# Gated cross-attention followed by a gated top-two mixture-of-experts feed-forward

A Trainium2 kernel in raw Bass, and a series of changes to it. Each change is traced through the code, then its result is given.

The kernel takes eight batches of 512 tokens through layer norm, four-head cross-attention and a gated residual, then routes each token to two experts. In each batch the tensor, scalar and vector engines walk sixteen attention units and thread the projection, output and routing steps of neighbouring batches, numbered in PRE, POST and BOTH, between them. Operands are split into high and low parts, and products accumulate in PSUM banks. Scattered rows then go through the expert layers in tiles of 256 and are added back into acc_rows in DRAM. Only semaphores order the five instruction streams: each finished step counts up a semaphore and its consumers wait for an absolute count.

## The inputs

The reference program's inputs, by name, type and shape:

~~~text
x: float32 [8, 512, 256]
ctx_768: float32 [8, 512, 192]
g_xattn: float32 [1]
g_ffn: float32 [1]
L0_xattn_Wq: float32 [256, 256]
L0_xattn_Wk: float32 [256, 192]
L0_xattn_Wv: float32 [256, 192]
L0_xattn_Wo: float32 [256, 256]
L0_xattn_bo: float32 [256]
L0_ffn_router_ln_scale: float32 [256]
L0_ffn_router_ln_bias: float32 [256]
L0_ffn_router_w: float32 [8, 256]
L0_ffn_router_b: float32 [8]
L0_ffn_expert_ln_scale: float32 [8, 256]
L0_ffn_expert_ln_bias: float32 [8, 256]
L0_ffn_w1: float32 [8, 1024, 256]
L0_ffn_b1: float32 [8, 1024]
L0_ffn_w2: float32 [8, 256, 1024]
L0_ffn_b2: float32 [8, 256]
~~~

## The kernel

This version passes the check below. Parts that the changes do not touch are left out, as marked.

~~~python
from contextlib import ExitStack
import concourse.bass as bass
from concourse import mybir
ALU = mybir.AluOpType
ACT = mybir.ActivationFunctionType
AX = mybir.AxisListType
F32 = mybir.dt.float32
F16 = mybir.dt.float16
I32 = mybir.dt.int32
P = 128
W_SCALE = 64.0
LN_EPS, LN2_EPS = 1e-5, 1e-6
FAR_BELOW = -3.0e38
TILE = 256
ROW_EXTRA = 4
COL_TOKEN, COL_G2, COL_DG, COL_E1 = range(4)
def build(nc, x, ctxT, g_xattn, g_ffn, WqT, WkT, WvT, WoT, bo, rls, rlb, rwT, rb, els, elb, w1T, b1, w2T, b2, out):
    B, S, D = x.shape
    DKV = ctxT.shape[1]
    E, _, H = w1T.shape
    HEADS, HD = 4, D // 4
    T = B * S
    NT_TOK = S // P
    DC = D // P
    KVP = DKV // 2
    HC = H // P
    NT = (2 * T) // TILE + E - 1
    REGION = T + TILE
    ROW = D + ROW_EXTRA
    UNITS = NT_TOK * HEADS
    QSCALE = float(HD) ** -0.5
# ... lines 32 to 37 left out
    rows_dram = nc.dram_tensor("expert_rows", (E * REGION + TILE, ROW), F32, kind="Internal").ap()
    acc_dram = nc.dram_tensor("acc_rows", (T + TILE, D), F32, kind="Internal").ap()
    acc_v = acc_dram[0:T, :].rearrange("(b j p) d -> b p j d", p=P, j=NT_TOK)
    def bc(ap1, n):
        return ap1.rearrange("(a d) -> a d", a=1).to_broadcast([n, ap1.shape[0]])
    with ExitStack() as stack:
        def sb(name, shape, dt=F32):
            return stack.enter_context(nc.sbuf_tensor(name, shape, dt))
        def sem(name):
            return stack.enter_context(nc.semaphore(name))
# ... lines 48 to 52 left out
        def take(n_bytes, dt=F32):
            at = used[0]
            used[0] += n_bytes
            assert used[0] <= E * HC * D * 4
            v = arena[:, at // 4:(at + n_bytes) // 4]
            return v if dt is F32 else v.bitcast(dt)
        def heads_of():
            return take(HEADS * S * 2, F16).rearrange("p (h s) -> p h s", h=HEADS)
# ... lines 61 to 138 left out
        psum = stack.enter_context(nc.psum_tensor("psum", [P, 8, 512], F32))
# ... lines 140 to 147 left out
        wqkvo_in = [sem(f"wqkvo_in{i}") for i in range(2)]
        x_loaded, ctx_loaded, xres_loaded = sem("x_loaded"), sem("ctx_loaded"), sem("xres_loaded")
        stage_in = [sem(f"stage_in{i}") for i in range(2)]
        const_pool, const_dve = sem("const_pool"), sem("const_dve")
        gates_done, gates_tanh, rbias_mm, rbias_done = sem("gates_done"), sem("gates_tanh"), sem("rbias_mm"), sem("rbias_done")
        wqkvo_hi, wqkvo_lo = sem("wqkvo_hi"), sem("wqkvo_lo")
        ln_stats, ln_done, ln_step = sem("ln_stats"), sem("ln_done"), sem("ln_step")
        ctx_hi_done, ctx_lo_done = sem("ctx_hi_done"), sem("ctx_lo_done")
        res_ready = sem("res_ready")
        side_mm, side_hi, side_done = sem("side_mm"), sem("side_hi"), sem("side_done")
        score_mm, max_done, exp_done = sem("score_mm"), sem("max_done"), sem("exp_done")
        pT_mm, pT_hi_done, pT_lo_done, pv_mm = sem("pT_mm"), sem("pT_hi_done"), sem("pT_lo_done"), sem("pv_mm")
        on_done = sem("on_done")
        x2_stored = sem("x2_stored")
        z_stats = sem("z_stats")
        z_done, z_step = sem("z_done"), sem("z_step")
        dve, chain = sem("dve"), sem("chain")
        masked, gap_sub, inv_done, gate_step = sem("masked"), sem("gap_sub"), sem("inv_done"), sem("gate_step")
        x_bn, z_bn = sem("x_bn"), sem("z_bn")
        gap_done, gap_exp = sem("gap_done"), sem("gap_exp")
        rows_ready, rows_sent = sem("rows_ready"), sem("rows_sent")
        stage_scaled, stage_hi, stage_lo = sem("stage_scaled"), sem("stage_hi"), sem("stage_lo")
        w2_lo_done = sem("w2_lo_done")
        pads_ready, pads_sent, tables = sem("pads_ready"), sem("pads_sent"), sem("tables")
        rows_in = [sem(f"rows_in{i}") for i in range(2)]
        zT_mm, z_aff_done, z_hi_done, z_lo_done = sem("zT_mm"), sem("z_aff_done"), sem("z_hi_done"), sem("z_lo_done")
        h_mm, gelu_done, h_hi_done, h_lo_done = sem("h_mm"), sem("gelu_done"), sem("h_hi_done"), sem("h_lo_done")
        y_mm, y_done, y_added = sem("y_mm"), sem("y_done"), sem("y_added")
        out_stored = sem("out_stored")
        settled = sem("settled")
        PRE = ["xT0", "xT1", "q0", "q1", "k0", "k1", "v0", "v1"]
        POST = ["oT0", "oT1", "out0", "out1", "zT0", "zT1", "logits", "prefix"]
        BOTH = ["oT0", "oT1", "out0", "out1", "xT0", "xT1", "q0", "q1", "k0", "zT0", "zT1", "k1", "logits", "v0", "v1", "prefix"]
        NO_HI = ("out0", "out1", "logits", "prefix")
        def numbered(names, units, n0, hi0):
            rows, hi = [], hi0
            for i, (name, u) in enumerate(zip(names, units)):
                rows.append((name, u, n0 + i, hi, i % 2))
                hi += name not in NO_HI
            return rows
        FIRST = numbered(PRE, range(8), 0, 0)
        LAST = numbered(POST, range(8), 16 * B - 8, 8 * B + 4 * (B - 1))
        def steps_of(b):
            if isinstance(b, int) and b == 0:
                return numbered(PRE, range(0, UNITS, 2), 8, 8)
            if isinstance(b, int) and b == B - 1:
                return numbered(POST, [BOTH.index(s) for s in POST], b * 16, (b + 1) * 8 + (b - 1) * 4)
            return numbered(BOTH, range(UNITS), b * 16, (b + 1) * 8 + (b - 1) * 4)
        def wait(eng, s, n):
            if not isinstance(n, int) or n > 0:
                eng.wait_ge(s, n)
        def settle(eng):
            eng.sem_inc(settled, 1)
        def over_batches(eng, body):
            body(0, 0)
            with eng.Fori(0, (B - 2) // 2) as i:
                body(i * 2 + 1, 1)
                body(i * 2 + 2, 0)
            body(B - 1, (B - 1) % 2)
        def over_tiles(eng, body):
            body(0, 0)
            with eng.Fori(0, (NT - 3) // 2) as i:
                body(i * 2 + 1, 1)
                body(i * 2 + 2, 0)
        PIECES = E * DC
        SMALL_LOADS = 11
        block = stack.enter_context(nc.Block())
        @block.sync
        def _(sp):
            sp.dma_start(x_in, x_v[0]).then_inc(x_loaded, 16)
            sp.dma_start(ctx_in[0:KVP], ctx_v[0]).then_inc(ctx_loaded, 16)
            sp.dma_start(stage[0][:, 0:512].rearrange("p (c n) -> p c n", c=DC), WqT.rearrange("(c p) n -> p c n", p=P)).then_inc(wqkvo_in[0], 16)
            sp.dma_start(stage[0][:, 512:1024].rearrange("p (c n) -> p c n", c=DC), WoT.rearrange("(c p) n -> p c n", p=P)).then_inc(wqkvo_in[0], 16)
            sp.dma_start(stage[1][0:KVP, 0:512].rearrange("p (c n) -> p c n", c=2), WkT.rearrange("(c p) n -> p c n", p=KVP)).then_inc(wqkvo_in[1], 16)
            sp.dma_start(stage[1][0:KVP, 512:1024].rearrange("p (c n) -> p c n", c=2), WvT.rearrange("(c p) n -> p c n", p=KVP)).then_inc(wqkvo_in[1], 16)
            sp.dma_start(gx[:, :], bc(g_xattn, P)).then_inc(small_in, 16)
            sp.dma_start(gf[:, :], bc(g_ffn, P)).then_inc(small_in, 16)
# ... lines 225 to 237 left out
            def batch(b, par):
                if not (isinstance(b, int) and b == B - 1):
                    wait(sp, ln_done, b + 1)
                    settle(sp)
                    sp.dma_start(x_in, x_v[b + 1] if isinstance(b, int) else x_v[bass.ds(b + 1, 1)].rearrange("a p j d -> (a p) j d")).then_inc(x_loaded, 16)
                    sp.wait_ge(ctx_hi_done, b + 1)
                    sp.wait_ge(ctx_lo_done, b + 1)
                    settle(sp)
                    sp.dma_start(ctx_in[0:KVP], ctx_v[b + 1] if isinstance(b, int) else ctx_v[bass.ds(b + 1, 1)].rearrange("a p c s -> (a p) c s")).then_inc(ctx_loaded, 16)
                for s in range(2):
                    n = b * 2 + s
                    if isinstance(b, int) and b == 0:
                        sp.wait_ge(wqkvo_lo, 4)
                    else:
                        sp.wait_ge(stage_lo, n - 1)
                        settle(sp)
                    sp.dma_start(stage[s][:, :], w1_v[n] if isinstance(b, int) else w1_v[bass.ds(n, 1)].rearrange("a p h -> (a p) h")).then_inc(stage_in[s], 16)
                if not (isinstance(b, int) and b == 0):
                    store_x2(b - 1)
                    sp.wait_ge(z_done, b)
                    settle(sp)
                    sp.wait_ge(x2_stored, 16 * b)
                    settle(sp)
                    sp.dma_start(x2, x_v[b] if isinstance(b, int) else x_v[bass.ds(b, 1)].rearrange("a p j d -> (a p) j d")).then_inc(xres_loaded, 16)
            def store_x2(b):
                sp.wait_ge(z_stats, b + 1)
                settle(sp)
                sp.dma_start(acc_v[b] if isinstance(b, int) else acc_v[bass.ds(b, 1)].rearrange("a p j d -> (a p) j d"), x2).then_inc(x2_stored, 16)
            over_batches(sp, batch)
            for n in range(PIECES):
                sp.wait_ge(stage_lo, PIECES + n - 1)
                sp.dma_start(stage[n % 2][:, :].rearrange("p (c d) -> p c d", d=D), w2_v[n]).then_inc(stage_in[n % 2], 16)
                if n == 1:
                    store_x2(B - 1)
            sp.wait_ge(tables, 2)
            for e in range(E):
                at = sp.value_load(pad_at[0:1, e:e + 1], min_val=e * REGION, max_val=e * REGION + T)
                sp.dma_start(rows_dram[bass.ds(at, TILE), :].rearrange("(s p) n -> p s n", p=P), pad_rows[:, :, :]).then_inc(pads_sent, 16)
            sp.wait_ge(pads_sent, 16 * (2 + E))
            sp.wait_ge(rows_sent, 16 * 2 * NT_TOK * B)
            def load_rows(j, par):
                at = sp.value_load(tile_row[0:1, j:j + 1] if isinstance(j, int) else tile_row[0:1, bass.ds(j, 1)], min_val=0, max_val=E * REGION)
                sp.dma_start(rows_r[par][:, :, :], rows_dram[bass.ds(at, TILE), :].rearrange("(s p) n -> p s n", p=P)).then_inc(rows_in[par], 16)
            load_rows(0, 0)
            load_rows(1, 1)
            def more_rows(j, par):
                sp.wait_ge(zT_mm, j + 1)
                sp.wait_ge(z_lo_done, j + 1)
                settle(sp)
                load_rows(j + 2, par)
            over_tiles(sp, more_rows)
            sp.wait_ge(x2_stored, 16 * B)
            sp.wait_ge(y_added, 16 * 2 * NT)
            sp.dma_start(out_v, acc_dram[0:T, :]).then_inc(out_stored, 16)
            sp.wait_ge(out_stored, 16)
        @block.gpsimd
        def _(pool):
            pool.memset(ident[:, :], 0.0).then_inc(const_pool, 1)
            pool.memset(before[:, :], 1.0).then_inc(const_pool, 1)
            pool.memset(pad_rows[:, :, :], 0.0).then_inc(const_pool, 1)
            pool.memset(half[:, :], -0.5).then_inc(const_pool, 1)
            pool.iota(code_i[:, :, :], pattern=[[0, NT_TOK], [-1, E]], base=E, channel_multiplier=0).then_inc(const_pool, 1)
            pool.iota(region_i[:, :], pattern=[[REGION, E]], base=0, channel_multiplier=0).then_inc(const_pool, 1)
            pool.iota(tok_i[:, :], pattern=[[P, T // P]], base=0, channel_multiplier=1).then_inc(const_pool, 1)
            pool.iota(tile_i[:, :], pattern=[[1, NT]], base=0, channel_multiplier=0).then_inc(const_pool, 1)
            pool.iota(pad_i[:, :], pattern=[[P, 2]], base=T, channel_multiplier=1).then_inc(const_pool, 1)
            pool.wait_ge(const_pool, 9)
            pool.affine_select(out=ident[:, :], in_=ident[:, :], compare_op=ALU.not_equal, fill=1.0, base=0,
                               pattern=[[-1, P]], channel_multiplier=1).then_inc(const_pool, 1)
            pool.affine_select(out=before[:, :], in_=before[:, :], compare_op=ALU.is_gt, fill=0.0, base=0,
                               pattern=[[1, P]], channel_multiplier=-1).then_inc(const_pool, 1)
            def step(s, count, ins):
                ins.then_inc(s, 1)
                pool.wait_ge(s, count)
                settle(pool)
            LN_STEPS, Z_STEPS = 2, 7
            def normalise_x(b):
                pool.wait_ge(ln_stats, b + 1)
                settle(pool)
                c = b * LN_STEPS
                step(ln_step, c + 1, pool.tensor_scalar(rs[:, 0, :], mv[:, 0, :, 1], LN_EPS, None, ALU.add))
                step(ln_step, c + 2, pool.tensor_tensor(rs[:, 1, :], rs[:, 0, :], half[:, :], ALU.pow))
                for j in range(NT_TOK):
                    last = pool.tensor_scalar(xn[:, j, :], x_in[:, j, :], mv[:, 0, j, 0:1], rs[:, 1, j:j + 1], ALU.subtract, ALU.mult)
                last.then_inc(ln_done, 1)
            def ctx_low(b):
                pool.wait_ge(ctx_hi_done, b + 1)
                pool.tensor_tensor(ctx_lo[0:KVP], ctx_in[0:KVP], ctx_hi[0:KVP], ALU.subtract).then_inc(ctx_lo_done, 1)
            def residual(b):
                pool.wait_ge(xres_loaded, 16 * (b + 1))
                pool.tensor_tensor(x2, x2, tanh_bo[:, :].unsqueeze(1).to_broadcast([P, NT_TOK, D]), ALU.add).then_inc(res_ready, 1)
            def normalise_z(b):
                pool.wait_ge(z_stats, b + 1)
                settle(pool)
                c = b * Z_STEPS
                var = mv[:, 1, :, 1]
                step(z_step, c + 1, pool.tensor_scalar(rs[:, 2, :], var, LN_EPS, None, ALU.add))
                step(z_step, c + 2, pool.tensor_tensor(rs[:, 3, :], rs[:, 2, :], half[:, :], ALU.pow))
                step(z_step, c + 3, pool.tensor_tensor(rs[:, 4, :], rs[:, 3, :], rs[:, 3, :], ALU.mult))
                step(z_step, c + 4, pool.tensor_tensor(rs[:, 5, :], rs[:, 4, :], var, ALU.mult))
                step(z_step, c + 5, pool.tensor_scalar(rs[:, 5, :], rs[:, 5, :], LN2_EPS, None, ALU.add))
                step(z_step, c + 6, pool.tensor_tensor(rs[:, 6, :], rs[:, 5, :], half[:, :], ALU.pow))
                step(z_step, c + 7, pool.tensor_tensor(rs[:, 7, :], rs[:, 3, :], rs[:, 6, :], ALU.mult))
                wait(pool, rows_sent, b * 2 * NT_TOK * 16)
                settle(pool)
                for j in range(NT_TOK):
                    last = pool.tensor_scalar(rows_w[:, j, 0:D], x2[:, j, :], mv[:, 1, j, 0:1], rs[:, 7, j:j + 1], ALU.subtract, ALU.mult)
                last.then_inc(z_done, 1)
            def stage_low(n, lo, s):
                pool.wait_ge(stage_hi, n + 1)
                pool.tensor_tensor(lo[0], stage[s][:, :], lo[1], ALU.subtract).then_inc(stage_lo, 1)
            def scatter(b):
                pool.wait_ge(rows_ready, b + 1)
                settle(pool)
                for k in range(2):
                    for j in range(NT_TOK):
                        pool.indirect_dma_start(rows_dram[:, :], bass.IndirectOffsetOnAxis(ap=slot_i[:, k, j:j + 1], axis=0),
                                                rows_w[:, j, :], None).then_inc(rows_sent, 16)
            def w1_piece(t, n):
                return t[:, n * H:(n + 1) * H] if isinstance(n, int) else t[:, bass.ds(n * H, H)]
            pool.wait_ge(gates_done, 1)
            ctx_low(0)
            normalise_x(0)
            residual(0)
            def batch(b, par):
                if not (isinstance(b, int) and b == B - 1):
                    normalise_x(b + 1)
                    ctx_low(b + 1)
                if not (isinstance(b, int) and b == 0):
                    normalise_z(b - 1)
                for s in range(2):
                    n = b * 2 + s
                    stage_low(n, (w1_piece(w1_lo, n), w1_piece(w1_hi, n)), s)
                if not (isinstance(b, int) and b == 0):
                    residual(b)
                    scatter(b - 1)
# ... lines 374 to 380 left out
            def add_rows(j, par):
                pool.wait_ge(y_done, j + 1)
                if not isinstance(j, int) or j > 0:
                    pool.wait_ge(y_added, 32 * j)
                settle(pool)
                for s in range(2):
                    pool.indirect_dma_start(acc_dram[:, :], bass.IndirectOffsetOnAxis(ap=y_idx[par][:, s:s + 1], axis=0),
                                            y_out[par][:, s, :], None, compute_op=ALU.add).then_inc(y_added, 16)
            add_rows(0, 0)
            with pool.Fori(0, (NT - 1) // 2) as i:
                add_rows(i * 2 + 1, 1)
                add_rows(i * 2 + 2, 0)
            pool.wait_ge(y_added, 32 * NT)
        @block.scalar
        def _(act):
# ... lines 396 to 398 left out
            def ctx_high(b):
                act.wait_ge(ctx_loaded, 16 * (b + 1))
                if not (isinstance(b, int) and b == 0):
                    act.wait_ge(side_mm, (b - 1) * 16 if not isinstance(b, int) else max((b - 1) * 16, 8))
                act.activation(ctx_hi[0:KVP], ctx_in[0:KVP], ACT.Copy).then_inc(ctx_hi_done, 1)
            def side_high(name, b, n, m):
                if name in NO_HI:
# ... lines 406 to 409 left out
                if name[:-1] == "xT":
                    act.activation(xT_hi[:, int(name[-1]), :], src, ACT.Copy).then_inc(side_hi, 1)
                elif name[:-1] == "oT":
                    act.activation(oT_hi[:, int(name[-1]), :], src, ACT.Copy).then_inc(side_hi, 1)
                elif name[:-1] == "zT":
                    act.activation(zrT_hi[:, int(name[-1]), :], src, ACT.Copy).then_inc(side_hi, 1)
            def proj_high(name, par, n, m):
                act.wait_ge(side_mm, n + 1)
                c, src = int(name[-1]), bank_m[m]
                if name[0] == "v":
                    act.activation(v_hi[par][:, 2 * c:2 * c + 2, :].rearrange("p j d -> p (j d)"), src, ACT.Copy, scale=1.0 / W_SCALE).then_inc(side_hi, 1)
                    return
                dst, scale = (q_st[par], QSCALE / W_SCALE) if name[0] == "q" else (k_hl[par], 1.0 / W_SCALE)
                act.activation(dst[0:64, 2 * c, :], src[0:64, :], ACT.Copy, scale=scale)
                act.activation(dst[0:64, 2 * c + 1, :], src[64:128, :], ACT.Copy, scale=scale).then_inc(side_hi, 1)
            def side(step, b, par):
                name, _, n, _, m = step
                if name[0] in "qkv":
                    proj_high(name, par, n, m)
                else:
                    side_high(name, b, n, m)
            ctx_high(0)
            for st in FIRST:
                side(st, 0, 0)
            def batch(b, par):
                steps = {s[1]: s for s in steps_of(b)}
                for u in range(UNITS):
                    g, t = b * UNITS + u, u % 2
                    act.wait_ge(max_done, g + 1)
                    wait(act, pT_mm, g - 1)
                    if u % HEADS == 0:
                        wait(act, on_done, b * NT_TOK + u // HEADS - 1)
                    act.activation(prob[t], bank_s[t], ACT.Exp, bias=neg_max[:, t:t + 1],
                                   accum_out=p_sum[:, (u // HEADS) % 2, u % HEADS:u % HEADS + 1]).then_inc(exp_done, 1)
                    act.wait_ge(pT_mm, g + 1)
                    wait(act, pv_mm, g - 1)
                    act.activation(pT_hi[t], bank_t[t], ACT.Copy).then_inc(pT_hi_done, 1)
                    if u in steps:
                        name = steps[u][0]
                        side(steps[u], b - 1 if name in POST else b + 1, 1 - par)
                    if u == 3 and not (isinstance(b, int) and b == B - 1):
                        ctx_high(b + 1)
                    if u == 14 and not (isinstance(b, int) and b == 0):
                        gap(b - 1)
            def gap(b):
                act.wait_ge(gap_done, b + 1)
                act.activation(top[:, 5, :], top[:, 4, :], ACT.Exp).then_inc(gap_exp, 1)
            over_batches(act, batch)
            for n in range(PIECES):
                if n == 0:
                    act.wait_ge(pv_mm, B * UNITS)
                if n < 2 * len(POST) and n % 2 == 0 and n // 2 < 6:
                    side(LAST[n // 2], B - 1, (B - 1) % 2)
                act.wait_ge(stage_in[n % 2], 16 * (PIECES // 2 + n // 2 + 1))
                act.activation(stage[n % 2][:, :], stage[n % 2][:, :], ACT.Copy, scale=W_SCALE).then_inc(stage_scaled, 1)
                act.wait_ge(stage_scaled, PIECES + n + 1)
                act.activation(w2_hi[:, n * H:(n + 1) * H], stage[n % 2][:, :], ACT.Copy).then_inc(stage_hi, 1)
            gap(B - 1)
            act.wait_ge(tables, 2)
            def rows_high(j):
                act.wait_ge(z_aff_done, j + 1)
                act.activation(z_hi[:, :, :], z_aff[:, :, :], ACT.Copy).then_inc(z_hi_done, 1)
            def gelus(j):
                e = act.value_load(tile_expert[0:1, j:j + 1] if isinstance(j, int) else tile_expert[0:1, bass.ds(j, 1)], min_val=0, max_val=E - 1)
                for m in range(HC // 2):
                    act.wait_ge(h_mm, j * 4 + m + 1)
                    wait(act, h_lo_done, (j - 1) * 4 + m + 1)
                    for i in range(2):
                        hc = 2 * m + i
                        last = act.activation(hid[:, m, i * TILE:(i + 1) * TILE], bank_h[m][:, i * TILE:(i + 1) * TILE], ACT.Gelu,
                                              bias=b1_s[:, bass.ds(e * HC + hc, 1)], scale=1.0 / W_SCALE)
                    last.then_inc(gelu_done, 1)
# ... lines 482 to 484 left out
            def tile(j):
                gelus(j + 1)
                rows_high(j + 2)
# ... lines 488 to 491 left out
        def _(pe):
            def products(dst, pairs, start=True, stop=True):
                for i, (a, b_) in enumerate(pairs):
                    last = pe.matmul(dst, a, b_, start=start and i == 0, stop=stop and i == len(pairs) - 1)
                return last
            def three(a_hi, a_lo, b_hi, b_lo):
                return [(a_hi, b_hi), (a_hi, b_lo), (a_lo, b_hi)]
            def side(step, b, par):
                name, _, n, hi, m = step
                dst, c = bank_m[m], int(name[-1]) if name[-1].isdigit() else 0
                wait(pe, side_done, n - 1)
                kind = name.rstrip("01")
                if kind in ("xT", "oT", "zT"):
# ... lines 505 to 507 left out
                    elif kind == "oT":
                        pe.wait_ge(on_done, (b + 1) * NT_TOK)
                        src = o_n[par]
                    else:
                        pe.wait_ge(z_done, b + 1)
                        src = rows_w
                    for j in range(NT_TOK):
# ... lines 515 to 561 left out
            def scores(g, u, par):
                t, h, j = u % 2, u % HEADS, u // HEADS
                wait(pe, exp_done, g - 1)
                q = q_st[par][:, h, j * P:(j + 1) * P]
                products(bank_s[t], [(q, k_hl[par][:, h, :]), (q, k_lh[par][:, h, :])]).then_inc(score_mm, 1)
            def turn(g, u):
                t = u % 2
                pe.wait_ge(exp_done, g + 1)
                wait(pe, pT_lo_done, g - 1)
                for k in range(S // P):
                    last = pe.transpose(bank_t[t][:, k * P:(k + 1) * P], prob[t][:, k * P:(k + 1) * P], ident[:, :])
                last.then_inc(pT_mm, 1)
            def weigh(g, u, par, b):
                t, h, j = u % 2, u % HEADS, u // HEADS
                if h == 0:
                    wait(pe, on_done, b * NT_TOK + j - 1)
                pe.wait_ge(pT_lo_done, g + 1)
                cols, pairs = slice(h * HD, (h + 1) * HD), []
# ... lines 580 to 582 left out
                products(bank_o[j % 2][:, cols], pairs).then_inc(pv_mm, 1)
            pe.wait_ge(const_pool, 11)
            pe.wait_ge(const_dve, 1)
            for k in range(DC):
# ... lines 587 to 594 left out
            def batch(b, par):
                steps = {s[1]: s for s in steps_of(b)}
                for u in range(UNITS):
                    g = b * UNITS + u
                    last_batch = isinstance(b, int) and b == B - 1
                    if u < UNITS - 1:
                        scores(g + 1, u + 1, par)
                    elif not last_batch:
                        k1 = [s for s in steps_of(b) if s[0] == "k1"][0]
                        pe.wait_ge(side_done, k1[2] + 1)
                        scores(g + 1, 0, 1 - par)
                    if u > 0:
                        weigh(g - 1, u - 1, par, b)
                    elif not (isinstance(b, int) and b == 0):
                        weigh(g - 1, UNITS - 1, 1 - par, b - 1)
                    turn(g, u)
                    if u in steps:
                        name = steps[u][0]
                        side(steps[u], b - 1 if name in POST else b + 1, 1 - par)
# ... lines 614 to 617 left out
            def expert_of(j):
                return pe.value_load(tile_expert[0:1, j:j + 1] if isinstance(j, int) else tile_expert[0:1, bass.ds(j, 1)], min_val=0, max_val=E - 1)
            def rows_turn(j, par):
                pe.wait_ge(rows_in[par], (j // 2 + 1) * 16 if isinstance(j, int) else j * 8 + 16 - 8 * par)
                wait(pe, z_aff_done, j)
                for c in range(DC):
                    for s in range(2):
                        last = pe.transpose(bank_z[:, c * TILE + s * P:c * TILE + (s + 1) * P], rows_r[par][:, s, c * P:(c + 1) * P], ident[:, :])
                last.then_inc(zT_mm, 1)
            def hidden(j, e):
                pe.wait_ge(z_lo_done, j + 1)
                for m in range(HC // 2):
                    wait(pe, gelu_done, (j - 1) * 4 + m + 1)
                    for i in range(2):
                        pairs = []
# ... lines 633 to 637 left out
            def back(j, e, par):
                wait(pe, y_done, j - 1)
                pe.wait_ge(h_lo_done, j * 4 + 4)
                for s in range(2):
# ... lines 642 to 654 left out
            def tile(j, par):
                hidden(j + 1, expert_of(j + 1))
                rows_turn(j + 2, par)
                back(j, expert_of(j), par)
# ... lines 659 to 663 left out
        def _(v):
            v.memset(ones[:, :], 1.0).then_inc(dve, 1)
            v.memset(one8[:, :], 1.0).then_inc(dve, 1)
            v.wait_ge(const_pool, 9)
            v.tensor_copy(code[:, :, :], code_i[:, :, :]).then_inc(dve, 1)
            v.tensor_copy(region_f[:, :], region_i[:, :]).then_inc(dve, 1)
# ... lines 670 to 674 left out
            for k in range(DC):
                v.tensor_copy(rlb_bc[:, k, :], rlb_s[:, k:k + 1].to_broadcast([P, P])).then_inc(dve, 1)
                v.tensor_scalar(rw_sc[:, k, :], rw_raw[:, k, :], rls_s[:, k:k + 1], W_SCALE, ALU.mult, ALU.mult).then_inc(dve, 1)
            v.wait_ge(dve, 11)
            v.tensor_copy(rw_hi[:, :, :], rw_sc[:, :, :]).then_inc(dve, 1)
            v.wait_ge(dve, 12)
            v.tensor_tensor(rw_lo[:, :, :], rw_sc[:, :, :], rw_hi[:, :, :], ALU.subtract).then_inc(const_dve, 1)
            v.wait_ge(gates_tanh, 2)
            v.tensor_scalar(gxw[:, :], gx[:, :], 1.0 / W_SCALE, None, ALU.mult).then_inc(dve, 1)
            v.tensor_scalar(tanh_bo[:, :], tanh_bo[:, :], gx[:, 0:1], None, ALU.mult).then_inc(gates_done, 1)
            def x_stats(b):
                v.wait_ge(x_loaded, 16 * (b + 1))
                wait(v, ln_done, b)
                for j in range(NT_TOK):
                    last = v.bn_stats(stats[:, 0, j, :], x_in[:, j, :])
# ... lines 690 to 707 left out
            for i, (hi, lo, src) in enumerate([
                    (wq_hi, wq_lo, stage[0][:, 0:512]), (wo_hi, wo_lo, stage[0][:, 512:1024]),
                    (wk_hi, wk_lo, stage[1][0:KVP, 0:512]), (wv_hi, wv_lo, stage[1][0:KVP, 512:1024])]):
                v.wait_ge(wqkvo_in[i // 2], 32)
                v.tensor_scalar(hi[:, :, :].rearrange("p c n -> p (c n)"), src, W_SCALE, None, ALU.mult).then_inc(wqkvo_hi, 1)
                v.wait_ge(wqkvo_hi, i + 1)
                v.scalar_tensor_tensor(out=lo[:, :, :].rearrange("p c n -> p (c n)"), in0=src, scalar=W_SCALE,
                                       in1=hi[:, :, :].rearrange("p c n -> p (c n)"), op0=ALU.mult, op1=ALU.subtract).then_inc(wqkvo_lo, 1)
            v.wait_ge(rbias_mm, 1)
            v.tensor_tensor(rbias[:, :], bank_s[0][:, 0:E], rbias[:, :], ALU.add).then_inc(rbias_done, 1)
            CHAIN = 19
            def chained(c, ins):
                ins.then_inc(chain, 1)
                v.wait_ge(chain, c)
# ... lines 722 to 734 left out
                    chained(at + 4, v.tensor_reduce(top[:, 2 * k + 1, :], tmp8[:, :, :], AX.X, ALU.max))
                    chained(at + 5, v.tensor_tensor(hot[:, :, :], code[:, :, :], top[:, 2 * k + 1, :].unsqueeze(2).to_broadcast(shape), ALU.is_equal))
                    if k == 0:
                        v.scalar_tensor_tensor(out=logit2[:, :, :], in0=hot1[:, :, :], scalar=FAR_BELOW, in1=logit[:, :, :],
                                               op0=ALU.mult, op1=ALU.add).then_inc(masked, 1)
                        v.wait_ge(masked, b + 1)
                v.tensor_tensor(top[:, 4, :], top[:, 2, :], top[:, 0, :], ALU.subtract).then_inc(gap_sub, 1)
                v.wait_ge(gap_sub, b + 1)
                v.tensor_tensor(hot16[:, :, :], hot1[:, :, :], hot2[:, :, :], ALU.add).then_inc(gap_done, 1)
            def slots(b, n, m):
                c = b * CHAIN + 10
                shape = [P, NT_TOK, E]
                wait(v, rows_sent, b * 2 * NT_TOK * 16)
                v.wait_ge(gap_exp, b + 1)
                chained(c + 1, v.tensor_scalar(top[:, 6, :], top[:, 5, :], 1.0, None, ALU.add))
                chained(c + 2, v.reciprocal(top[:, 6, :], top[:, 6, :]))
                chained(c + 3, v.tensor_scalar(top[:, 6, :], top[:, 6, :], gf[:, 0:1], None, ALU.mult))
                chained(c + 4, v.tensor_tensor(rows_w[:, :, D + COL_G2], top[:, 6, :], top[:, 5, :], ALU.mult))
                v.tensor_tensor(rows_w[:, :, D + COL_DG], top[:, 6, :], rows_w[:, :, D + COL_G2], ALU.subtract)
                v.tensor_copy(rows_w[:, :, D + COL_E1], top[:, 1, :])
                v.tensor_copy(rows_w[:, :, D + COL_TOKEN], tok_f[:, b * NT_TOK:(b + 1) * NT_TOK] if isinstance(b, int) else tok_f[:, bass.ds(b * NT_TOK, NT_TOK)])
                v.wait_ge(side_mm, n + 1)
                chained(c + 5, v.tensor_tensor(place[:, :, :], bank_m[m][:, 0:NT_TOK * E].rearrange("p (j e) -> p j e", j=NT_TOK),
                                               base[:, :].unsqueeze(1).to_broadcast(shape), ALU.add))
                v.tensor_tensor(base[:, :], bank_m[m][:, NT_TOK * E:(NT_TOK + 1) * E], base[:, :], ALU.add).then_inc(side_done, 1)
                chained(c + 6, v.tensor_tensor(tmp8[:, :, :], hot1[:, :, :], place[:, :, :], ALU.mult))
                chained(c + 7, v.tensor_reduce(slot_f[:, 0, :], tmp8[:, :, :], AX.X, ALU.add))
                chained(c + 8, v.tensor_tensor(tmp8[:, :, :], hot2[:, :, :], place[:, :, :], ALU.mult))
                chained(c + 9, v.tensor_reduce(slot_f[:, 1, :], tmp8[:, :, :], AX.X, ALU.add))
                v.tensor_copy(slot_i[:, :, :], slot_f[:, :, :]).then_inc(rows_ready, 1)
            def side(step, b, par):
                name, _, n, hi, m = step
                src, c = bank_m[m], int(name[-1]) if name[-1].isdigit() else 0
                kind = name.rstrip("01")
                if name == "logits":
                    return route(b, n, m)
                if name == "prefix":
                    return slots(b, n, m)
                if kind == "out":
                    v.wait_ge(side_mm, n + 1)
                    v.wait_ge(res_ready, b + 1)
                    half_of = x2[:, 2 * c:2 * c + 2, :].rearrange("p j d -> p (j d)")
                    v.scalar_tensor_tensor(out=half_of, in0=src, scalar=gxw[:, 0:1], in1=half_of, op0=ALU.mult, op1=ALU.add).then_inc(side_done, 1)
                    return
                v.wait_ge(side_hi, hi + 1)
                if kind in ("xT", "oT", "zT"):
                    h, l = {"xT": (xT_hi, xT_lo), "oT": (oT_hi, oT_lo), "zT": (zrT_hi, zrT_lo)}[kind]
                    v.tensor_tensor(l[:, c, :], src, h[:, c, :], ALU.subtract).then_inc(side_done, 1)
                elif kind == "v":
                    h, l = (t[par][:, 2 * c:2 * c + 2, :].rearrange("p j d -> p (j d)") for t in (v_hi, v_lo))
                    v.scalar_tensor_tensor(out=l, in0=src, scalar=1.0 / W_SCALE, in1=h, op0=ALU.mult, op1=ALU.subtract).then_inc(side_done, 1)
                elif kind == "q":
                    for i in range(2):
                        last = v.scalar_tensor_tensor(out=q_st[par][64:128, 2 * c + i, :], in0=src[64 * i:64 * i + 64, :], scalar=QSCALE / W_SCALE,
                                                      in1=q_st[par][0:64, 2 * c + i, :], op0=ALU.mult, op1=ALU.subtract)
                    last.then_inc(side_done, 1)
                else:
                    for i in range(2):
                        h = 2 * c + i
                        v.tensor_copy(k_lh[par][64:128, h, :], k_hl[par][0:64, h, :])
                        v.scalar_tensor_tensor(out=k_hl[par][64:128, h, :], in0=src[64 * i:64 * i + 64, :], scalar=1.0 / W_SCALE,
                                               in1=k_hl[par][0:64, h, :], op0=ALU.mult, op1=ALU.subtract)
                        last = v.scalar_tensor_tensor(out=k_lh[par][0:64, h, :], in0=src[64 * i:64 * i + 64, :], scalar=1.0 / W_SCALE,
                                                      in1=k_hl[par][0:64, h, :], op0=ALU.mult, op1=ALU.subtract)
                    last.then_inc(side_done, 1)
            for st in FIRST:
                side(st, 0, 0)
            def batch(b, par):
                steps = {s[1]: s for s in steps_of(b)}
                first, final = isinstance(b, int) and b == 0, isinstance(b, int) and b == B - 1
                for u in range(UNITS):
                    g, t = b * UNITS + u, u % 2
                    if u == 0:
                        row_max(g, 0)
                    if u < UNITS - 1:
                        row_max(g + 1, 1 - t)
                    v.wait_ge(pT_hi_done, g + 1)
                    v.tensor_tensor(pT_lo[t], bank_t[t], pT_hi[t], ALU.subtract).then_inc(pT_lo_done, 1)
                    if u % HEADS == 0 and not (first and u == 0):
                        if u == 0:
                            normalise(b - 1, NT_TOK - 1, 1 - par)
                        else:
                            normalise(b, u // HEADS - 1, par)
                    if u == 0 and not final:
                        x_stats(b + 1)
                    if u in steps:
                        name = steps[u][0]
                        side(steps[u], b - 1 if name in POST else b + 1, 1 - par)
                        if name == "out1":
                            z_statistics(b - 1, steps[u][2])
                    if u in (5, 9):
                        s = (u - 5) // 4
                        n = b * 2 + s
                        v.wait_ge(stage_in[s], b * 16 + 16)
                        v.tensor_scalar(stage[s][:, :], stage[s][:, :], W_SCALE, None, ALU.mult).then_inc(stage_scaled, 1)
                        v.wait_ge(stage_scaled, n + 1)
                        v.tensor_copy(w1_hi[:, n * H:(n + 1) * H] if isinstance(n, int) else w1_hi[:, bass.ds(n * H, H)],
                                      stage[s][:, :]).then_inc(stage_hi, 1)
            def row_max(g, t):
                v.wait_ge(score_mm, g + 1)
                wait(v, exp_done, g - 1)
                v.tensor_reduce(neg_max[:, t:t + 1], bank_s[t], AX.X, ALU.max, negate=True).then_inc(max_done, 1)
            def normalise(b, j, par):
                n = b * NT_TOK + j
                v.wait_ge(pv_mm, (n + 1) * HEADS)
                wait(v, on_done, n)
                v.reciprocal(p_inv[:, :], p_sum[:, j % 2, :]).then_inc(inv_done, 1)
                v.wait_ge(inv_done, n + 1)
                v.tensor_tensor(o_n[par][:, j, :].rearrange("p (h d) -> p h d", h=HEADS),
                                bank_o[j % 2][:, 0:D].rearrange("p (h d) -> p h d", h=HEADS),
                                p_inv[:, :].unsqueeze(2).to_broadcast([P, HEADS, HD]), ALU.mult).then_inc(on_done, 1)
            over_batches(v, batch)
            normalise(B - 1, NT_TOK - 1, (B - 1) % 2)
# ... lines 848 to 873 left out
            def expert_of(j):
                return v.value_load(tile_expert[0:1, j:j + 1] if isinstance(j, int) else tile_expert[0:1, bass.ds(j, 1)], min_val=0, max_val=E - 1)
            def rows_split(j, par, e):
                v.wait_ge(zT_mm, j + 1)
                wait(v, z_hi_done, j)
                for c in range(DC):
                    col = bass.ds(e * DC + c, 1)
# ... lines 881 to 886 left out
            def split_hidden(j, par):
                wait(v, y_mm, j - 1)
                for m in range(HC // 2):
                    cols = slice(m * 2 * TILE, (m + 1) * 2 * TILE)
                    v.wait_ge(gelu_done, j * 4 + m + 1)
                    v.tensor_copy(h_hi[par][:, cols], hid[:, m, :]).then_inc(h_hi_done, 1)
                    v.wait_ge(h_hi_done, j * 4 + m + 1)
                    v.tensor_tensor(h_lo[par][:, cols], hid[:, m, :], h_hi[par][:, cols], ALU.subtract).then_inc(h_lo_done, 1)
            def finish_rows(j, par, e):
                mine = extras[:, j, :, :] if isinstance(j, int) else extras[:, bass.ds(j, 1), :, :].rearrange("p a s n -> p (a s) n")
                wait(v, y_added, 32 * (j - 1))
                wait(v, y_done, j)
                v.tensor_copy(y_idx[par][:, :], mine[:, :, COL_TOKEN])
# ... lines 900 to 913 left out
            def tile(j, par):
                split_hidden(j + 1, 1 - par)
                rows_split(j + 2, par, expert_of(j + 2))
                finish_rows(j, par, expert_of(j))
# ... lines 918 to 921 left out
_OUT_SHAPE = (8, 512, 256)
def kernel(**inputs):
# ... lines 924 to 926 left out
    def a(name):
        return np.asarray(inputs[name])
    E = a("L0_ffn_w1").shape[0]
# ... lines 930 to 952 left out
    for name, value in arrays.items():
        value = np.ascontiguousarray(value)
        maps[f"in_{name}"] = value
        args.append(nc.dram_tensor(f"in_{name}", value.shape, mybir.dt.from_np(value.dtype), kind="ExternalInput").ap())
    out = nc.dram_tensor("out", _OUT_SHAPE, F32, kind="ExternalOutput").ap()
# ... lines 958 to 961 left out
~~~

## The check

Each version is built for the chip and then run in the instruction-level simulator with its race detector on. The run must end, and the outputs must be finite and agree with the reference within bounds. A version can fail by a data race (a PSUM bank conflict among them), a semaphore race, a deadlock, NaN or inf, wrong values, a read of memory that it has not written, or a refusal by the build. The simulator fills memory that was never written with NaN and refuses most reads of bytes that still belong to an earlier tile.

## Change 1, to the kernel above

~~~diff
--- before.py
+++ after.py
@@ -157,7 +157,8 @@
         side_mm, side_hi, side_done = sem("side_mm"), sem("side_hi"), sem("side_done")
         score_mm, max_done, exp_done = sem("score_mm"), sem("max_done"), sem("exp_done")
         pT_mm, pT_hi_done, pT_lo_done, pv_mm = sem("pT_mm"), sem("pT_hi_done"), sem("pT_lo_done"), sem("pv_mm")
-        on_done = sem("on_done")
+        on_done, k_swapped = sem("on_done"), sem("k_swapped")
+        x_scale_ready, z_scale_ready = sem("x_scale_ready"), sem("z_scale_ready")
         x2_stored = sem("x2_stored")
         z_stats = sem("z_stats")
         z_done, z_step = sem("z_done"), sem("z_step")
@@ -175,9 +176,9 @@
         y_mm, y_done, y_added = sem("y_mm"), sem("y_done"), sem("y_added")
         out_stored = sem("out_stored")
         settled = sem("settled")
-        PRE = ["xT0", "xT1", "q0", "q1", "k0", "k1", "v0", "v1"]
+        PRE = ["k0", "k1", "xT0", "xT1", "v0", "q0", "q1", "v1"]
         POST = ["oT0", "oT1", "out0", "out1", "zT0", "zT1", "logits", "prefix"]
-        BOTH = ["oT0", "oT1", "out0", "out1", "xT0", "xT1", "q0", "q1", "k0", "zT0", "zT1", "k1", "logits", "v0", "v1", "prefix"]
+        BOTH = ["k0", "oT0", "oT1", "k1", "out0", "out1", "xT0", "xT1", "v0", "q0", "zT0", "zT1", "q1", "logits", "v1", "prefix"]
         NO_HI = ("out0", "out1", "logits", "prefix")
         def numbered(names, units, n0, hi0):
             rows, hi = [], hi0
@@ -338,7 +339,6 @@
                 step(z_step, c + 5, pool.tensor_scalar(rs[:, 5, :], rs[:, 5, :], LN2_EPS, None, ALU.add))
                 step(z_step, c + 6, pool.tensor_tensor(rs[:, 6, :], rs[:, 5, :], half[:, :], ALU.pow))
                 step(z_step, c + 7, pool.tensor_tensor(rs[:, 7, :], rs[:, 3, :], rs[:, 6, :], ALU.mult))
-                wait(pool, rows_sent, b * 2 * NT_TOK * 16)
                 settle(pool)
                 for j in range(NT_TOK):
                     last = pool.tensor_scalar(rows_w[:, j, 0:D], x2[:, j, :], mv[:, 1, j, 0:1], rs[:, 7, j:j + 1], ALU.subtract, ALU.mult)
@@ -353,6 +353,7 @@
                     for j in range(NT_TOK):
                         pool.indirect_dma_start(rows_dram[:, :], bass.IndirectOffsetOnAxis(ap=slot_i[:, k, j:j + 1], axis=0),
                                                 rows_w[:, j, :], None).then_inc(rows_sent, 16)
+                pool.wait_ge(rows_sent, (b + 1) * 2 * NT_TOK * 16)
             def w1_piece(t, n):
                 return t[:, n * H:(n + 1) * H] if isinstance(n, int) else t[:, bass.ds(n * H, H)]
             pool.wait_ge(gates_done, 1)
@@ -744,7 +745,7 @@
             def slots(b, n, m):
                 c = b * CHAIN + 10
                 shape = [P, NT_TOK, E]
-                wait(v, rows_sent, b * 2 * NT_TOK * 16)
+                v.wait_ge(z_done, b + 1)
                 v.wait_ge(gap_exp, b + 1)
                 chained(c + 1, v.tensor_scalar(top[:, 6, :], top[:, 5, :], 1.0, None, ALU.add))
                 chained(c + 2, v.reciprocal(top[:, 6, :], top[:, 6, :]))
~~~

The change reorders PRE and BOTH so that k0 comes first and k1 earlier, declares three semaphores, and moves the rows_sent wait behind scatter while slots waits on z_done. Two things are to be checked: whether ctx_high(b + 1) can run before any engine needs its ctx_hi for k0, and whether q_st is complete before the scores that follow the side_done wait on k1.

steps_of(0) numbers PRE from n = 8, so k0 now sits at unit 0 with n = 8, made for batch b + 1 = 1. Its operand is batch 1's context, split by ctx_high(1) on the scalar engine and ctx_low(1) on GpSimd. FIRST leaves side_mm at 8. At unit 0 the scalar engine enters proj_high and waits for side_mm >= 9. Its ctx_high(b + 1) stands later in the same program, under u == 3.

The ninth side_mm needs the k0 product, which needs ctx_hi and ctx_lo of batch 1. ctx_low(1) waits for ctx_hi_done >= 2, and ctx_high(0) has left it at 1. The second increment comes from ctx_high(1), behind the wait for the ninth side_mm. The circle is closed.

For q_st, the wait on k1 asks for side_done >= 10, while q0 is n = 13. Yet v1, n = 15, has already waited for 14 through wait(pe, side_done, n - 1), which covers heads 0 and 1. The next k0, n = 16, waits for 15 before head 2 is scored. This place holds; k0 stops the kernel.

Verdict: it deadlocks.

Result: the version deadlocked.

~~~text
DeadlockException: Deadlock detected!
simulate(): machine quiescent with 54 timeline(s) still parked — deadlock:
  core 0 I-1006: parked on SemWait { wait: SyncWait { sync_type: semaphore, id: 122, ant_name: Some("side_mm"), wait_mode: sem_ge_imm, wait_value: Some(9), wait_reg: None }, receive_overhead_ns: 8 }
  core 0 I-1007: parked on DeviceAcquire { device: Engine { engine: Activation, component: WAIT_STAGE }, role: OTHER, parts: DeviceParts { mask: 65535, mode: 0 } }
  core 0 I-1009: parked on DeviceAcquire { device: Engine { engine: Activation, component: WAIT_STAGE }, role: OTHER, parts: DeviceParts { mask: 65535, mode: 0 } }
  core 0 I-1011: parked on DeviceAcquire { device: Engine { engine: Activation, component: WAIT_STAGE }, role: OTHER, parts: DeviceParts { mask: 65535, mode: 0 } }
[cut]
~~~

## Change 2, to the kernel above

~~~diff
--- before.py
+++ after.py
@@ -174,7 +174,6 @@
         h_mm, gelu_done, h_hi_done, h_lo_done = sem("h_mm"), sem("gelu_done"), sem("h_hi_done"), sem("h_lo_done")
         y_mm, y_done, y_added = sem("y_mm"), sem("y_done"), sem("y_added")
         out_stored = sem("out_stored")
-        settled = sem("settled")
         PRE = ["xT0", "xT1", "q0", "q1", "k0", "k1", "v0", "v1"]
         POST = ["oT0", "oT1", "out0", "out1", "zT0", "zT1", "logits", "prefix"]
         BOTH = ["oT0", "oT1", "out0", "out1", "xT0", "xT1", "q0", "q1", "k0", "zT0", "zT1", "k1", "logits", "v0", "v1", "prefix"]
@@ -197,7 +196,7 @@
             if not isinstance(n, int) or n > 0:
                 eng.wait_ge(s, n)
         def settle(eng):
-            eng.sem_inc(settled, 1)
+            eng.wait_ge(const_pool, 9)
         def over_batches(eng, body):
             body(0, 0)
             with eng.Fori(0, (B - 2) // 2) as i:
@@ -255,7 +254,6 @@
                 if not (isinstance(b, int) and b == 0):
                     store_x2(b - 1)
                     sp.wait_ge(z_done, b)
-                    settle(sp)
                     sp.wait_ge(x2_stored, 16 * b)
                     settle(sp)
                     sp.dma_start(x2, x_v[b] if isinstance(b, int) else x_v[bass.ds(b, 1)].rearrange("a p j d -> (a p) j d")).then_inc(xres_loaded, 16)
@@ -338,7 +336,6 @@
                 step(z_step, c + 5, pool.tensor_scalar(rs[:, 5, :], rs[:, 5, :], LN2_EPS, None, ALU.add))
                 step(z_step, c + 6, pool.tensor_tensor(rs[:, 6, :], rs[:, 5, :], half[:, :], ALU.pow))
                 step(z_step, c + 7, pool.tensor_tensor(rs[:, 7, :], rs[:, 3, :], rs[:, 6, :], ALU.mult))
-                wait(pool, rows_sent, b * 2 * NT_TOK * 16)
                 settle(pool)
                 for j in range(NT_TOK):
                     last = pool.tensor_scalar(rows_w[:, j, 0:D], x2[:, j, :], mv[:, 1, j, 0:1], rs[:, 7, j:j + 1], ALU.subtract, ALU.mult)
@@ -353,6 +350,7 @@
                     for j in range(NT_TOK):
                         pool.indirect_dma_start(rows_dram[:, :], bass.IndirectOffsetOnAxis(ap=slot_i[:, k, j:j + 1], axis=0),
                                                 rows_w[:, j, :], None).then_inc(rows_sent, 16)
+                pool.wait_ge(rows_sent, (b + 1) * 2 * NT_TOK * 16)
             def w1_piece(t, n):
                 return t[:, n * H:(n + 1) * H] if isinstance(n, int) else t[:, bass.ds(n * H, H)]
             pool.wait_ge(gates_done, 1)
@@ -744,7 +742,7 @@
             def slots(b, n, m):
                 c = b * CHAIN + 10
                 shape = [P, NT_TOK, E]
-                wait(v, rows_sent, b * 2 * NT_TOK * 16)
+                v.wait_ge(z_done, b + 1)
                 v.wait_ge(gap_exp, b + 1)
                 chained(c + 1, v.tensor_scalar(top[:, 6, :], top[:, 5, :], 1.0, None, ALU.add))
                 chained(c + 2, v.reciprocal(top[:, 6, :], top[:, 6, :]))
~~~

The change turns settle into a wait on const_pool, drops one call in sp, moves the rows_sent wait behind scatter, and makes slots wait on z_done. Two things are to be checked: whether rows_w and slot_i are rewritten only after the previous scatter has finished reading them, and whether sp's waits on z_done and x2_stored both hold before x2 is reloaded.

scatter(b) issues 2 × 4 indirect DMAs that read rows_w and slot_i, each adding 16 to rows_sent, so batches 0 to b add up to (b + 1) * 128. The wait now behind them asks for exactly that sum. By the Trainium skill's DMA page only the full count means the data has landed, and no later scatter is yet issued that could fill it. normalise_z(b + 1) follows in pool's program, so its writes of rows_w[:, j, 0:D] come after those reads. slots(b + 1) waits for z_done >= b + 2, set by the last tensor_scalar of normalise_z(b + 1), so the extra columns and slot_i are ordered through it.

For x2, sp issues the store of batch b - 1, then passes sp.wait_ge(z_done, b) and sp.wait_ge(x2_stored, 16 * b) in program order before the reload. The first covers the read in normalise_z(b - 1), the second b stores of 16. settle tests const_pool >= 9, raised by pool's nine opening instructions, which stand before any wait, so it blocks nothing.

Verdict: it passes the check.

Result: the version passed the check.

## Change 3, on top of change 2

~~~diff
--- before.py
+++ after.py
@@ -174,6 +174,7 @@
         h_mm, gelu_done, h_hi_done, h_lo_done = sem("h_mm"), sem("gelu_done"), sem("h_hi_done"), sem("h_lo_done")
         y_mm, y_done, y_added = sem("y_mm"), sem("y_done"), sem("y_added")
         out_stored = sem("out_stored")
+        settled = sem("settled")
         PRE = ["xT0", "xT1", "q0", "q1", "k0", "k1", "v0", "v1"]
         POST = ["oT0", "oT1", "out0", "out1", "zT0", "zT1", "logits", "prefix"]
         BOTH = ["oT0", "oT1", "out0", "out1", "xT0", "xT1", "q0", "q1", "k0", "zT0", "zT1", "k1", "logits", "v0", "v1", "prefix"]
@@ -196,7 +197,7 @@
             if not isinstance(n, int) or n > 0:
                 eng.wait_ge(s, n)
         def settle(eng):
-            eng.wait_ge(const_pool, 9)
+            eng.sem_inc(settled, 1)
         def over_batches(eng, body):
             body(0, 0)
             with eng.Fori(0, (B - 2) // 2) as i:
@@ -255,11 +256,9 @@
                     store_x2(b - 1)
                     sp.wait_ge(z_done, b)
                     sp.wait_ge(x2_stored, 16 * b)
-                    settle(sp)
                     sp.dma_start(x2, x_v[b] if isinstance(b, int) else x_v[bass.ds(b, 1)].rearrange("a p j d -> (a p) j d")).then_inc(xres_loaded, 16)
             def store_x2(b):
                 sp.wait_ge(z_stats, b + 1)
-                settle(sp)
                 sp.dma_start(acc_v[b] if isinstance(b, int) else acc_v[bass.ds(b, 1)].rearrange("a p j d -> (a p) j d"), x2).then_inc(x2_stored, 16)
             over_batches(sp, batch)
             for n in range(PIECES):
@@ -281,9 +280,11 @@
             def more_rows(j, par):
                 sp.wait_ge(zT_mm, j + 1)
                 sp.wait_ge(z_lo_done, j + 1)
-                settle(sp)
                 load_rows(j + 2, par)
-            over_tiles(sp, more_rows)
+            with sp.Fori(0, (NT - 3) // 2) as i:
+                more_rows(i * 2, 0)
+                more_rows(i * 2 + 1, 1)
+            more_rows(NT - 3, (NT - 3) % 2)
             sp.wait_ge(x2_stored, 16 * B)
             sp.wait_ge(y_added, 16 * 2 * NT)
             sp.dma_start(out_v, acc_dram[0:T, :]).then_inc(out_stored, 16)
~~~

The change makes settle increment settled again, removes its calls around the x2 transfers and in more_rows, and replaces over_tiles in sp with its own loop and a closing call. Two things are to be checked: whether more_rows runs once for each tile with the right rows_r parity, and whether the z_stats, z_done and x2_stored waits still order the transfers of x2.

T is 8 * 512 = 4096, and PIECES = E * DC equals the 16 w1 pieces of eight batches, so E = 8 and NT = 32 + 7 = 39. The loop makes (39 - 3) // 2 = 18 trips over j = 0 to 35, and the closing call takes j = 36 with parity 0. load_rows(j + 2, par) thus fetches tiles 2 to 38 after tiles 0 and 1, even tiles into rows_r[0] and odd ones into rows_r[1]. For tile 38 rows_turn waits for rows_in[0] >= 320, which is 20 even loads of 16. Tile j + 2 replaces tile j only after zT_mm >= j + 1, raised by the last transpose of tile j, and z_lo_done >= j + 1.

store_x2(b - 1) waits for z_stats >= b directly before its transfer. The reload then stands behind z_done >= b, set after normalise_z(b - 1) reads x2, and x2_stored >= 16 * b, the full count of b stores. The Trainium skill's DMA page puts such waits on the issuing sequencer before dispatch. The removed calls tested const_pool >= 9, a condition on constants alone.

Verdict: it passes the check.

Result: the version passed the check.

## Change 4, on top of change 2

~~~diff
--- before.py
+++ after.py
@@ -174,6 +174,7 @@
         h_mm, gelu_done, h_hi_done, h_lo_done = sem("h_mm"), sem("gelu_done"), sem("h_hi_done"), sem("h_lo_done")
         y_mm, y_done, y_added = sem("y_mm"), sem("y_done"), sem("y_added")
         out_stored = sem("out_stored")
+        settled = sem("settled")
         PRE = ["xT0", "xT1", "q0", "q1", "k0", "k1", "v0", "v1"]
         POST = ["oT0", "oT1", "out0", "out1", "zT0", "zT1", "logits", "prefix"]
         BOTH = ["oT0", "oT1", "out0", "out1", "xT0", "xT1", "q0", "q1", "k0", "zT0", "zT1", "k1", "logits", "v0", "v1", "prefix"]
@@ -196,7 +197,7 @@
             if not isinstance(n, int) or n > 0:
                 eng.wait_ge(s, n)
         def settle(eng):
-            eng.wait_ge(const_pool, 9)
+            eng.sem_inc(settled, 1)
         def over_batches(eng, body):
             body(0, 0)
             with eng.Fori(0, (B - 2) // 2) as i:
@@ -254,6 +255,7 @@
                 if not (isinstance(b, int) and b == 0):
                     store_x2(b - 1)
                     sp.wait_ge(z_done, b)
+                    settle(sp)
                     sp.wait_ge(x2_stored, 16 * b)
                     settle(sp)
                     sp.dma_start(x2, x_v[b] if isinstance(b, int) else x_v[bass.ds(b, 1)].rearrange("a p j d -> (a p) j d")).then_inc(xres_loaded, 16)
@@ -429,25 +431,40 @@
             ctx_high(0)
             for st in FIRST:
                 side(st, 0, 0)
+            def exponentials(b, u):
+                g, t, j = b * UNITS + u, u % 2, u // HEADS
+                act.wait_ge(max_done, g + 1)
+                wait(act, pT_mm, g - 1)
+                if u % HEADS == 0:
+                    wait(act, on_done, b * NT_TOK + j - 1)
+                act.activation(prob[t], bank_s[t], ACT.Exp, bias=neg_max[:, t:t + 1],
+                               accum_out=p_sum[:, j % 2, u % HEADS:u % HEADS + 1]).then_inc(exp_done, 1)
             def batch(b, par):
                 steps = {s[1]: s for s in steps_of(b)}
+                first, final = isinstance(b, int) and b == 0, isinstance(b, int) and b == B - 1
                 for u in range(UNITS):
                     g, t = b * UNITS + u, u % 2
-                    act.wait_ge(max_done, g + 1)
-                    wait(act, pT_mm, g - 1)
-                    if u % HEADS == 0:
-                        wait(act, on_done, b * NT_TOK + u // HEADS - 1)
-                    act.activation(prob[t], bank_s[t], ACT.Exp, bias=neg_max[:, t:t + 1],
-                                   accum_out=p_sum[:, (u // HEADS) % 2, u % HEADS:u % HEADS + 1]).then_inc(exp_done, 1)
+                    if u < UNITS - 1:
+                        exponentials(b, u + 1)
+                    elif not final:
+                        exponentials(b + 1, 0)
                     act.wait_ge(pT_mm, g + 1)
                     wait(act, pv_mm, g - 1)
                     act.activation(pT_hi[t], bank_t[t], ACT.Copy).then_inc(pT_hi_done, 1)
                     if u in steps:
                         name = steps[u][0]
                         side(steps[u], b - 1 if name in POST else b + 1, 1 - par)
-                    if u == 3 and not (isinstance(b, int) and b == B - 1):
+                    if u == 3 and not final:
                         ctx_high(b + 1)
-                    if u == 14 and not (isinstance(b, int) and b == 0):
+                    if u in (6, 10):
+                        s = (u - 6) // 4
+                        n = b * 2 + s
+                        act.wait_ge(stage_in[s], b * 16 + 16)
+                        act.activation(stage[s][:, :], stage[s][:, :], ACT.Copy, scale=W_SCALE).then_inc(stage_scaled, 1)
+                        act.wait_ge(stage_scaled, n + 1)
+                        act.activation(w1_hi[:, n * H:(n + 1) * H] if isinstance(n, int) else w1_hi[:, bass.ds(n * H, H)],
+                                       stage[s][:, :], ACT.Copy).then_inc(stage_hi, 1)
+                    if u == 14 and not first:
                         gap(b - 1)
             def gap(b):
                 act.wait_ge(gap_done, b + 1)
~~~

The change restores settled, issues the scalar engine's exponentials one unit ahead, and adds scaling and rounding of the w1 pieces to that engine. Two things are to be checked: whether every unit, the first included, has its prob written before turn reads it, and whether each stage piece is scaled once and counted once in stage_scaled and stage_hi across all engines.

In batch 0 the scalar engine's first call is exponentials(0, 1); later calls take u + 1 or exponentials(b + 1, 0), so unit 0 of batch 0 gets none. The vector engine's row_max(0, 0) and row_max(1, 1) satisfy max_done >= 2, so exponentials(0, 1) writes prob[1] and raises exp_done to 1. turn(0, 0) waits for exp_done >= 1, passes on unit 1's increment, and transposes prob[0]. The exponential that first fills prob[0] is exponentials(0, 2), which waits for pT_mm >= 1, the increment of turn(0, 0) itself. The transposes therefore read memory never written, NaN under the check, and fill all four 128-column pieces of bank_t[0]. The copy into pT_hi[0] then reads that bank.

The w1 pieces hold a second fault. The vector engine still scales stage[s] at units 5 and 9, and the scalar engine now does so again at 6 and 10. Each piece is scaled twice and counted twice in stage_scaled and stage_hi. At unit 0 the vector engine waits for pT_hi_done >= 1, raised by that copy, so the NaN is met first.

Verdict: it produces NaN or inf.

Result: the version produced NaN or inf.

~~~text
NonfiniteError: psum has 65536 nan elements, 100%
~~~
